# A change to a kernel

A Trainium2 kernel in raw Bass. Each change is traced through the code before it is run; then its result is given, and at the end why.

## The inputs

From the reference program:

~~~python
kernel_name = 'mk_decoder_preln_d1_seqx_r8_63d117'
~~~

The reference program's inputs, by name, type and shape:

~~~text
x: float32 [4, 512, 128]
ctx_1024: float32 [4, 77, 128]
L0_attn_wq: float32 [1024, 128]
L0_attn_wk: float32 [1024, 128]
L0_attn_wv: float32 [1024, 128]
L0_attn_wo: float32 [128, 1024]
L0_xattn_Wq: float32 [128, 128]
L0_xattn_bq: float32 [128]
L0_xattn_Wk: float32 [128, 128]
L0_xattn_bk: float32 [128]
L0_xattn_Wv: float32 [128, 128]
L0_xattn_bv: float32 [128]
L0_xattn_Wo: float32 [128, 128]
L0_xattn_bo: float32 [128]
L0_xattn_raw_thresholds: float32 [16, 1, 1]
L0_ffn_router_w: float32 [8, 128]
L0_ffn_experts_bias: float32 [8]
L0_ffn_w1: float32 [8, 128, 256]
L0_ffn_w3: float32 [8, 128, 256]
L0_ffn_w2: float32 [8, 256, 128]
L0_ffn_sw1: float32 [1, 128, 256]
L0_ffn_sw3: float32 [1, 128, 256]
L0_ffn_sw2: float32 [1, 256, 128]
~~~

## The kernel

This version passes the check below. Parts that the changes do not touch are left out, as marked.

~~~python
from contextlib import ExitStack
import concourse.bass as bass
from concourse import mybir
F32 = mybir.dt.float32
F32R = mybir.dt.float32r
U32 = mybir.dt.uint32
ALU = mybir.AluOpType
ACT = mybir.ActivationFunctionType
AX = mybir.AxisListType
P = 128
B, S, D = 4, 512, 128
NT = B * S // P
EPS = 1e-5
C, DH = 16, 64
GT = 32
POS = GT * C
HG = 8
PT = HG * GT
PARTS = B * S // PT
KB = POS // P
STEPS = HG * KB
LAG_ST, LAG_SM = 2, 8
XH, XD, XK = 16, 8, 77
XF = XH * XK
XC = (XF + P - 1) // P
XL = XF - (XC - 1) * P
E, HID = 8, 256
HC = (E + 1) * HID // P
def wait_for(eng, sem, count):
    if not (isinstance(count, int) and count <= 0):
        eng.wait_ge(sem, count)
class Chain:
    def __init__(self, eng, sem):
        self.eng, self.sem, self.count = eng, sem, 0
    def link(self, instruction):
        self.count += 1
        instruction.then_inc(self.sem, 1)
        return instruction
    def wait(self):
        self.eng.wait_ge(self.sem, self.count)
def normalize(dve, chain, x, stats, moments, rstd, work, xn, root_wanted, root_ready, xn_ready):
    for t in range(NT):
        chain.link(dve.bn_stats(stats[:, t, :], x[:, t, :]))
    chain.wait()
    for t in range(NT):
        chain.link(dve.bn_aggr(moments[:, t, :], stats[:, t, :]))
    chain.wait()
    var = work[:, 0, :]
    dve.tensor_scalar(var, moments[:, :, 1], EPS, None, ALU.add).then_inc(root_wanted, 1)
    dve.wait_ge(root_ready, 1)
    chain.link(dve.reciprocal(rstd[:, 0, :], work[:, 2, :]))
    chain.wait()
    chain.link(dve.tensor_tensor(work[:, 1, :], rstd[:, 0, :], rstd[:, 0, :], ALU.mult))
    chain.wait()
    chain.link(dve.tensor_tensor(work[:, 1, :], work[:, 1, :], var, ALU.mult))
    chain.wait()
    chain.link(dve.tensor_scalar(work[:, 1, :], work[:, 1, :], -0.5, 1.5, ALU.mult, ALU.add))
    chain.wait()
    chain.link(dve.tensor_tensor(rstd[:, 1, :], rstd[:, 0, :], work[:, 1, :], ALU.mult))
    chain.wait()
    for t in range(NT):
        last = dve.tensor_scalar(xn[:, t, :], x[:, t, :], moments[:, t, 0:1],
                                 rstd[:, 1, t:t + 1], ALU.subtract, ALU.mult)
    last.then_inc(xn_ready, 1)
def transpose_tokens(pe, xn, ident, banks, xn_ready, xnT_full, xnT_ready):
    pe.wait_ge(xn_ready, 1)
    for q in range(NT // 4):
        if q >= 2:
            pe.wait_ge(xnT_ready, q - 1)
        for i in range(4):
            last = pe.transpose(banks[:, q % 2, i * P:(i + 1) * P], xn[:, 4 * q + i, :], ident[:])
        last.then_inc(xnT_full, 1)
def round_tokens(act, banks, xnT_hi, xnT_full, xnT_hi_ready):
    for q in range(NT // 4):
        act.wait_ge(xnT_full, q + 1)
        act.activation(xnT_hi[:, q * 512:(q + 1) * 512], banks[:, q % 2, :], ACT.Copy).then_inc(xnT_hi_ready, 1)
def token_rests(dve, banks, xnT_hi, xnT_lo, xnT_hi_ready, xnT_ready):
    for q in range(NT // 4):
        cols = slice(q * 512, (q + 1) * 512)
        dve.wait_ge(xnT_hi_ready, q + 1)
        dve.tensor_tensor(xnT_lo[:, cols], banks[:, q % 2, :], xnT_hi[:, cols].bitcast(F32),
                          ALU.subtract).then_inc(xnT_ready, 1)
JOBS = {0: ("qk", 0), 1: ("qk", 1), 2: ("wo", 0), 3: ("wo", 1),
        **{s: ("qk", s - 2) for s in range(4, 18)},
        18: ("v", 0), 19: ("v", 1), 24: ("v", 2), 31: ("v", 3)}
def jobs_of(has_before, has_next):
    return {s: j for s, j in JOBS.items() if (has_before if j[0] == "wo" else has_next)}
FIRST_JOBS = [("qk", i) for i in range(C)] + [("v", i) for i in range(HG // 2)]
def jobs_before(part):
    return (part + 1) * len(FIRST_JOBS)
def self_attention(nc, sb, psum, sem, t):
    x = t["x"]
    xnT_hi, xnT_lo = sb("xnT_hi", [P, B * S], F32R), sb("xnT_lo", [P, B * S], F32R)
    w_hi = sb("wqk_hi", [P, 2, C, 2, DH], F32R)
    w_lo = sb("wqk_lo", [P, 2, C, 2, DH], F32R)
    wvT, woT = sb("wvT", [P, C * DH], F32), sb("woT", [P, C // 2, D], F32)
    qk = [sb(f"qk{s}", [P, 2, HG, C, GT], F32R) for s in range(2)]
    q_lo = [sb(f"q_lo{s}", [P, HG, C, GT], F32R) for s in range(2)]
    values = sb("values", [P, HG, KB, 2, DH], F32)
    probs = sb("probs", [P, 4, POS], F32)
    attn = sb("attn", [P, C // 2, PT], F32)
    diag = sb("diag", [P, 2, KB, P], F32R)
    neg_max = sb("neg_max", [P, 4, KB], F32)
    ln_sum, inv_sum = sb("ln_sum", [DH, POS], F32), sb("inv_sum", [DH, 2, POS], F32)
    x_part = sb("x_part", [P, PT], F32)
    ones_f, ones = sb("ones_f", [P, P], F32), sb("ones", [P, P], F32R)
    stats, moments = sb("stats", [P, NT, 6], F32), sb("moments", [P, NT, 2], F32)
    rstd, work = sb("rstd", [P, 2, NT], F32), sb("work", [P, 3, NT], F32)
    ident = t["ident"]
    w_raw = probs[:].rearrange("p a b -> p (a b)").rearrange("p (w c d) -> p w c d", w=2, c=C)
    xn = attn[:].rearrange("p a b -> p (a b)").rearrange("p (t d) -> p t d", t=NT)
    sc = psum("scores", [P, 2, POS], F32)
    st = psum("scoresT", [P, 2, POS], F32)
    ov = psum("out_and_sum", [P, 2, POS], F32)
    pj = psum("projected", [P, 2, POS], F32)
    x_loaded, w_loaded, wv_loaded = sem("x_loaded"), sem("w_loaded"), sem("wv_loaded")
    root_wanted, root_ready = sem("root_wanted"), sem("root_ready")
    dve_chain = sem("dve_chain")
    xn_ready, xnT_full, xnT_hi_ready, xnT_ready = sem("xn_ready"), sem("xnT_full"), sem("xnT_hi_ready"), sem("xnT_ready")
    w_hi_ready, w_ready, ones_ready = sem("w_hi_ready"), sem("w_ready"), sem("ones_ready")
    x_part_ready = sem("x_part_ready")
    job_full, hi_ready, qk_ready, v_ready = sem("job_full"), sem("hi_ready"), sem("qk_ready"), sem("v_ready")
    x_added = sem("x_added")
    sc_full, max_ready, diag_ready = sem("sc_full"), sem("max_ready"), sem("diag_ready")
    st_full, probs_ready = sem("st_full"), sem("probs_ready")
    ov_full, ln_ready, inv_ready, attn_ready = sem("ov_full"), sem("ln_ready"), sem("inv_ready"), sem("attn_ready")
    wo_full = sem("wo_full")
    def freed(job, part):
        kind, i = job
        if kind == "qk":
            return qk_ready, (part + 1) * C + i + 1
        if kind == "v":
            return v_ready, (part + 1) * (HG // 2) + i + 1
        return x_added, (part - 1) * 2 + i + 1
    def for_parts(eng, steps):
        steps(0, 0, False, True)
        with eng.Fori(0, (PARTS - 2) // 2) as r:
            steps(r * 2 + 1, 1, True, True)
            steps(r * 2 + 2, 0, True, True)
        steps(PARTS - 1, (PARTS - 1) % 2, True, False)
    with nc.Block() as block:
        @block.sync
        def _(sp):
            for q in range(4):
                sp.dma_start(x[:, 4 * q:4 * q + 4, :], t["x_in"][:, 4 * q:4 * q + 4, :]).then_inc(x_loaded, 16)
            sp.dma_start(ident[:], t["ident_in"]).then_inc(w_loaded, 16)
            sp.dma_start(w_raw[:, 0], t["wqT_in"]).then_inc(w_loaded, 16)
            sp.dma_start(w_raw[:, 1], t["wkT_in"]).then_inc(w_loaded, 16)
            sp.dma_start(wvT[:], t["wvT_in"]).then_inc(wv_loaded, 16)
            sp.dma_start(woT[:], t["woT_in"]).then_inc(wv_loaded, 16)
        @block.gpsimd
        def _(pool):
            pool.memset(ones_f[:], 1.0).then_inc(ones_ready, 1)
            pool.memset(values[:, :, :, 1, :], 1.0).then_inc(ones_ready, 1)
            pool.wait_ge(ones_ready, 2)
            pool.tensor_copy(ones[:], ones_f[:]).then_inc(ones_ready, 1)
            def part_of_x(part):
                at = bass.ds(part * PT, PT)
                pool.tensor_tensor(x_part[:], xnT_hi[:, at].bitcast(F32), xnT_lo[:, at].bitcast(F32),
                                   ALU.add).then_inc(x_part_ready, 1)
            def diagonal(g, gl):
                pool.wait_ge(max_ready, (g + 1) * KB)
                wait_for(pool, st_full, (g - 1) * KB)
                pool.tensor_tensor(diag[:, gl % 2], ident[:].rearrange("p (o d) -> p o d", o=1).broadcast_to([P, KB, P]),
                                   neg_max[:, gl % 4].rearrange("p (b o) -> p b o", o=1).broadcast_to([P, KB, P]),
                                   ALU.mult).then_inc(diag_ready, 1)
            def steps(part, slot, has_before, has_next):
                if has_next:
                    pool.wait_ge(v_ready, (part + 1) * (HG // 2))
                    part_of_x(part + 1)
                for gl in range(2, HG + 2 if has_next else HG):
                    diagonal(part * HG + gl, gl)
            pool.wait_ge(xnT_ready, 4)
            part_of_x(0)
            pool.wait_ge(w_loaded, 48)
            for g in range(2):
                diagonal(g, g)
            for_parts(pool, steps)
        @block.scalar
        def _(act):
            act.wait_ge(root_wanted, 1)
            act.activation(work[:, 2, :], work[:, 0, :], ACT.Sqrt).then_inc(root_ready, 1)
            act.wait_ge(w_loaded, 48)
            for w in range(2):
                act.activation(w_hi[:, w], w_raw[:, w].rearrange("p c (o d) -> p c o d", o=1).broadcast_to([P, C, 2, DH]),
                               ACT.Copy).then_inc(w_hi_ready, 1)
            round_tokens(act, pj, xnT_hi, xnT_full, xnT_hi_ready)
            def evacuate(job, slot, bank, part):
                kind, i = job
                if kind == "qk":
                    act.activation(qk[slot][:, :, :, i, :], pj[:, bank, :].rearrange("p (w g t) -> p w g t", w=2, g=HG),
                                   ACT.Copy).then_inc(hi_ready, 1)
                elif kind == "v":
                    act.activation(values[:, 2 * i:2 * i + 2, :, 0, :],
                                   pj[:, bank, :].rearrange("p (g b d) -> p g b d", g=2, b=KB),
                                   ACT.Copy).then_inc(v_ready, 1)
            def exponentials(m, ml):
                act.wait_ge(st_full, m + 1)
                act.activation(probs[:, ml % 4, :], st[:, ml % 2, :], ACT.Exp, scale=DH ** -0.5).then_inc(probs_ready, 1)
            def invert_sum(g, gl):
                act.wait_ge(ov_full, g + 1)
                act.activation(ln_sum[:], ov[DH:P, gl % 2, :], ACT.Ln).then_inc(ln_ready, 1)
                act.wait_ge(ln_ready, g + 1)
                act.activation(inv_sum[:, gl % 2, :], ln_sum[:], ACT.Exp, scale=-1.0).then_inc(inv_ready, 1)
            def steps(part, slot, has_before, has_next):
                jobs = jobs_of(has_before, has_next)
                order = list(jobs)
                for k in range(STEPS):
                    if k in jobs and jobs[k][0] != "wo":
                        act.wait_ge(job_full, jobs_before(part) + FIRST_JOBS.index(jobs[k]) + 1)
                        evacuate(jobs[k], 1 - slot, order.index(k) % 2, part)
                    if has_next or k + LAG_ST < STEPS:
                        exponentials(part * STEPS + k + LAG_ST, k + LAG_ST)
                    if k % KB == KB - 1:
                        invert_sum(part * HG + k // KB, k // KB)
            for n, job in enumerate(FIRST_JOBS):
                act.wait_ge(job_full, n + 1)
                evacuate(job, 0, n % 2, -1)
            for m in range(LAG_ST):
                exponentials(m, m)
            for_parts(act, steps)
        @block.vector
        def _(dve):
            chain = Chain(dve, dve_chain)
            dve.wait_ge(x_loaded, 64)
            normalize(dve, chain, x, stats, moments, rstd, work, xn, root_wanted, root_ready, xn_ready)
            for w in range(2):
                dve.wait_ge(w_hi_ready, w + 1)
                dve.tensor_tensor(w_lo[:, w], w_raw[:, w].rearrange("p c (o d) -> p c o d", o=1).broadcast_to([P, C, 2, DH]),
                                  w_hi[:, w].bitcast(F32), ALU.subtract).then_inc(w_ready, 1)
            token_rests(dve, pj, xnT_hi, xnT_lo, xnT_hi_ready, xnT_ready)
            def maximum(m, ml):
                dve.wait_ge(sc_full, m + 1)
                dve.tensor_reduce(neg_max[:, ml // KB % 4, ml % KB:ml % KB + 1], sc[:, ml % 2, :], AX.X, ALU.max,
                                  negate=True).then_inc(max_ready, 1)
            def rest(job, slot, bank, part):
                kind, i = job
                half = pj[:, bank, :].rearrange("p (w g t) -> p w g t", w=2, g=HG)
                if kind == "qk":
                    dve.wait_ge(hi_ready, (part + 1) * C + i + 1)
                    dve.tensor_tensor(q_lo[slot][:, :, i, :], half[:, 0], qk[slot][:, 0, :, i, :].bitcast(F32),
                                      ALU.subtract)
                    k_lo = qk[slot][DH:P, 1, :, i, :]
                    dve.tensor_tensor(k_lo, half[DH:P, 1], k_lo.bitcast(F32), ALU.subtract).then_inc(qk_ready, 1)
                elif kind == "wo":
                    dve.wait_ge(wo_full, (part - 1) * 2 + i + 1)
                    tile = bass.ds((part - 1) * 2 + i, 1)
                    dve.tensor_tensor(x[:, tile, :], x[:, tile, :], pj[:, bank, 0:D].rearrange("p (o d) -> p o d", o=1),
                                      ALU.add).then_inc(x_added, 1)
            def divide(g, gl):
                dve.wait_ge(inv_ready, g + 1)
                for odd in range(2):
                    view = lambda a: a.rearrange("p (c t) -> p c t", c=C)[:, odd::2, :]
                    out = dve.tensor_tensor(attn[DH * odd:DH * odd + DH, :, gl * GT:(gl + 1) * GT],
                                            view(ov[0:DH, gl % 2, :]), view(inv_sum[:, gl % 2, :]), ALU.mult)
                out.then_inc(attn_ready, 1)
            def steps(part, slot, has_before, has_next):
                jobs = jobs_of(has_before, has_next)
                order = list(jobs)
                for k in range(STEPS):
                    if has_next or k + LAG_SM < STEPS:
                        maximum(part * STEPS + k + LAG_SM, k + LAG_SM)
                    if k in jobs:
                        rest(jobs[k], 1 - slot, order.index(k) % 2, part)
                    if k % KB == KB - 1:
                        if k == KB - 1:
                            wait_for(dve, wo_full, part * 2)
                        divide(part * HG + k // KB, k // KB)
            for n, job in enumerate(FIRST_JOBS):
                rest(job, 0, n % 2, -1)
            for m in range(LAG_SM):
                maximum(m, m)
            for_parts(dve, steps)
            for i in range(2):
                rest(("wo", i), 0, i, PARTS)
        @block.tensor
        def _(pe):
            pe.wait_ge(w_loaded, 48)
            transpose_tokens(pe, xn, ident, pj, xn_ready, xnT_full, xnT_ready)
            def project(job, target, bank, free, part):
                kind, i = job
                if free is not None:
                    wait_for(pe, *free)
                if kind == "qk":
                    at = bass.ds(target * PT, PT)
                    for w in range(2):
                        out = pj[:, bank, w * PT:(w + 1) * PT]
                        hi = w_hi[:, w, i].rearrange("p o d -> p (o d)")
                        lo = w_lo[:, w, i].rearrange("p o d -> p (o d)")
                        pe.matmul(out, hi, xnT_hi[:, at], start=True, stop=False)
                        pe.matmul(out, hi, xnT_lo[:, at], start=False, stop=False)
                        last = pe.matmul(out, lo, xnT_hi[:, at], start=False, stop=True)
                elif kind == "v":
                    if i == 0:
                        pe.wait_ge(x_part_ready, target + 1)
                    wv = wvT[:].rearrange("p (b j d) -> p b j d", b=KB, j=4)
                    for e in range(2):
                        gl = 2 * i + e
                        for j in range(4):
                            last = pe.matmul(pj[GT * j:GT * j + GT, bank, e * 256:(e + 1) * 256],
                                             x_part[:, gl * GT:(gl + 1) * GT], wv[:, :, j, :], start=True, stop=True)
                else:
                    pe.wait_ge(attn_ready, (target + 1) * HG)
                    for c in range(C // 2):
                        last = pe.matmul(pj[:, bank, 0:D], attn[:, c, i * P:(i + 1) * P], woT[:, c, :],
                                         start=(c == 0), stop=(c == C // 2 - 1))
                    last.then_inc(wo_full, 1)
                    return
                last.then_inc(job_full, 1)
            def scores(m, ml, slot):
                b, g = ml % KB, ml // KB % HG
                wait_for(pe, max_ready, m - 1)
                flat = lambda w: qk[slot][:, w, g].rearrange("p c t -> p (c t)")
                pe.matmul(sc[:, ml % 2, :], flat(0)[:, b * P:(b + 1) * P], flat(1), start=True, stop=True)\
                  .then_inc(sc_full, 1)
            def weighted(m, ml, g):
                b, gl = ml % KB, ml // KB
                pe.wait_ge(probs_ready, m + 1)
                if b == 0:
                    wait_for(pe, attn_ready, g - 1)
                last = pe.matmul(ov[:, gl % 2, :], values[:, gl, b].rearrange("p o d -> p (o d)"),
                                 probs[:, ml % 4, :], start=(b == 0), stop=(b == KB - 1))
                if b == KB - 1:
                    last.then_inc(ov_full, 1)
            def scores_t_of(part, k, slot):
                b = k % KB
                g_of = k // KB % HG
                s = slot if k < STEPS else 1 - slot
                flat = lambda w: qk[s][:, w, g_of].rearrange("p c t -> p (c t)")
                keys = flat(1)[:, b * P:(b + 1) * P]
                out = st[:, k % 2, :]
                pe.matmul(out, keys, flat(0), start=True, stop=False)
                pe.matmul(out, keys, q_lo[s][:, g_of].rearrange("p c t -> p (c t)"), start=False, stop=False)
                if b == 0:
                    pe.wait_ge(diag_ready, part * HG + k // KB + 1)
                pe.matmul(out, ones[:], diag[:, k // KB % 2].rearrange("p b q -> p (b q)"), start=False, stop=True)\
                  .then_inc(st_full, 1)
            def steps(part, slot, has_before, has_next):
                jobs = jobs_of(has_before, has_next)
                order = list(jobs)
                for k in range(STEPS):
                    if k == 0:
                        pe.wait_ge(v_ready, (part + 1) * (HG // 2))
                    weighted(part * STEPS + k, k, part * HG + k // KB)
                    if has_next or k + LAG_ST < STEPS:
                        scores_t_of(part, k + LAG_ST, slot)
                    if has_next or k + LAG_SM < STEPS:
                        ahead = k + LAG_SM
                        if ahead == STEPS:
                            pe.wait_ge(qk_ready, (part + 2) * C)
                        scores(part * STEPS + ahead, ahead, slot if ahead < STEPS else 1 - slot)
                    if k in jobs:
                        n = order.index(k)
                        free = (freed(jobs[order[n - 2]], part) if n >= 2 else
                                freed(("v", HG // 2 - 2 + n), part - 1))
                        target = part - 1 if jobs[k][0] == "wo" else part + 1
                        project(jobs[k], target, n % 2, free, part)
            pe.wait_ge(w_ready, 2)
            pe.wait_ge(xnT_ready, 4)
            pe.wait_ge(wv_loaded, 32)
            for n, job in enumerate(FIRST_JOBS):
                project(job, 0, n % 2, freed(FIRST_JOBS[n - 2], -1) if n >= 2 else None, -1)
            pe.wait_ge(qk_ready, C)
            pe.wait_ge(ones_ready, 3)
            for m in range(LAG_SM):
                scores(m, m, 0)
# ... lines 367 to 371 left out
PREP = [("v", 0, (0,)), ("v", 1, (1,)), ("v", 2, (2,)), ("q", 0, (0,)), ("wo", 0, (1,)),
        ("max", 0, (0, 1, 2)), ("max", 1, (0, 1, 2)), ("max", 2, (0, 1, 2)), ("max", 3, (0, 1, 2)), ("turn", 0, (0,))]
V_CHUNKS = [range(0, 4), range(4, 8), range(8, XC)]
MAX_HEADS = [range(0, 6), range(6, 12), range(12, 16)]
# ... lines 376 to 378 left out
        for kind, i, banks in PREP:
# ... lines 380 to 386 left out
PLAN = prepare_plan()
def rows_of(j):
    return P if j < XC - 1 else XL
def cross_attention(nc, sb, psum, sem, t):
    x, ident = t["x"], t["ident"]
    xn = sb("xn2", [P, NT, D], F32)
    xnT_hi, xnT_lo = sb("xnT2_hi", [P, B * S], F32R), sb("xnT2_lo", [P, B * S], F32R)
    stats, moments = sb("stats2", [P, NT, 6], F32), sb("moments2", [P, NT, 2], F32)
    rstd, work = sb("rstd2", [P, 2, NT], F32), sb("work2", [P, 3, NT], F32)
# ... lines 396 to 419 left out
    ov, z = psum("out2", [P, S], F32), psum("sum2", [P, S], F32)
    w_in, c_in, h_in, rep_in = sem("xw_loaded"), sem("ctx_loaded"), sem("heads_loaded"), sem("rep_loaded")
    root_wanted, root_ready, dve_chain = sem("root_wanted2"), sem("root_ready2"), sem("dve_chain2")
    xn_ready, xnT_full, xnT_hi_ready, xnT_ready = sem("xn_ready2"), sem("xnT_full2"), sem("xnT_hi_ready2"), sem("xnT_ready2")
    w_hi_ready, w_ready, head_row_ready = sem("xw_hi_ready"), sem("xw_ready"), sem("head_row_ready")
# ... lines 425 to 435 left out
    with nc.Block() as block:
        @block.sync
        def _(sp):
            for dst, src in ((wqT, "xwqT_in"), (wkT, "xwkT_in"), (wvT, "xwvT_in"), (woT, "xwoT_in"), (bias, "xbias_in")):
                sp.dma_start(dst[:], t[src]).then_inc(w_in, 16)
            sp.dma_start(ctxT[:], t["ctxT_in"]).then_inc(c_in, 16)
            sp.dma_start(thr[:, 0:1], t["thr_in"]).then_inc(c_in, 16)
            sp.dma_start(head_row[:], t["head_row_in"]).then_inc(h_in, 16)
            sp.dma_start(head_col[:], t["head_col_in"]).then_inc(h_in, 16)
            sp.dma_start(bo[:], t["bo_in"].partition_broadcast(P)).then_inc(h_in, 16)
            sp.dma_start(own_head[:], t["own_head_in"]).then_inc(h_in, 16)
            for b in range(B):
                src = t["ctxT_in"][:, b, :].rearrange("p (o k) -> p o k", o=1).broadcast_to([P, XH, XK])
                sp.dma_start(ctx_rep[:, b, :].rearrange("p (h k) -> p h k", h=XH), src).then_inc(rep_in, 16)
        @block.gpsimd
        def _(pool):
            def keys(b, part):
                w, half = part // 2, slice(8 * (part % 2), 8 * (part % 2) + 8)
                src, dst = ((k_hi, keys_hi), (k_lo, keys_lo))[w]
                pool.tensor_tensor(dst[:, b % 2, half, :],
                                   src[:, b, :].bitcast(F32).rearrange("p (o k) -> p o k", o=1).broadcast_to([P, 8, XK]),
                                   head_col[:, half].rearrange("p (h o) -> p h o", o=1).broadcast_to([P, 8, XK]),
                                   ALU.mult).then_inc(keys_ready, 1)
            pool.wait_ge(h_in, 64)
            pool.wait_ge(k_split, 1)
            for part in range(4):
                keys(0, part)
            pool.wait_ge(xn_ready, 1)
            pool.tensor_tensor(x[:], x[:], bo[:].rearrange("p (o d) -> p o d", o=1).broadcast_to([P, NT, D]),
                               ALU.add).then_inc(bo_added, 1)
            for b in range(B):
                for j in range(XC):
                    n, r = b * XC + j, rows_of(j)
                    if 1 <= j < 5 and b + 1 < B:
                        keys(b + 1, j - 1)
                    pool.wait_ge(e_ready, n + 1)
                    wait_for(pool, chunk_done, n - 2)
                    pool.tensor_tensor(p[0:r, n % 3], e[0:r, n % 3], mask[0:r, n % 3], ALU.mult).then_inc(p_ready, 1)
        @block.scalar
        def _(act):
            act.wait_ge(thr_done, 2)
            act.activation(thr[:, 3:4], thr[:, 2:3], ACT.Exp).then_inc(thr_step, 1)
            act.wait_ge(thr_step, 1)
            act.activation(thr[:, 4:5], thr[:, 3:4], ACT.Ln, bias=1.0).then_inc(thr_step, 1)
            act.wait_ge(root_wanted, 1)
            act.activation(work[:, 2, :], work[:, 0, :], ACT.Sqrt).then_inc(root_ready, 1)
            act.wait_ge(w_in, 80)
            act.activation(wq_hi[:], wqT[:], ACT.Copy).then_inc(w_hi_ready, 1)
            act.wait_ge(h_in, 64)
            act.activation(head_row_r[:], head_row[:], ACT.Copy).then_inc(head_row_ready, 1)
            act.wait_ge(k_ready, 1)
            act.activation(k_hi[:], k_all[:], ACT.Copy).then_inc(k_hi_ready, 1)
            act.wait_ge(setup_read, 1)
            round_tokens(act, pb, xnT_hi, xnT_full, xnT_hi_ready)
# ... lines 490 to 492 left out
            for round_ in range(-1, B):
                if round_ >= 0:
                    for j in range(XC):
# ... lines 496 to 499 left out
                        wait_for(act, p_ready, n - 2)
                        act.activation(e[0:r, n % 3], sc[0:r, n % 3], ACT.Exp, scale=XD ** -0.5).then_inc(e_ready, 1)
                    act.wait_ge(num_ready, round_ + 1)
                    act.activation(out_T[:], num[:], ACT.Identity, bias=bias[:, 2:3]).then_inc(outT_ready, 1)
# ... lines 504 to 506 left out
        def _(dve):
            chain = Chain(dve, dve_chain)
            dve.wait_ge(c_in, 32)
            chain.link(dve.tensor_scalar(thr[:, 1:2], thr[:, 0:1], -1.0, None, ALU.mult))
            dve.tensor_reduce(ctx_sum[:], ctxT[:], AX.X, ALU.add).then_inc(sum_ready, 1)
            chain.wait()
            dve.tensor_tensor(thr[:, 2:3], thr[:, 0:1], thr[:, 1:2], ALU.min).then_inc(thr_done, 1)
# ... lines 514 to 518 left out
            chain.wait()
            dve.tensor_scalar(thr[:, 0:1], thr[:, 1:2], XD ** 0.5, None, ALU.mult).then_inc(thr_done, 1)
            dve.wait_ge(first_full, 1)
            dve.wait_ge(w_in, 80)
            dve.tensor_scalar(k_all[:].rearrange("p b k -> p (b k)"), pb[:, 0, 0:B * XK], bias[:, 1:2], None,
                              ALU.add).then_inc(k_ready, 1)
            dve.tensor_copy(v_sum[:], pb[:, 1, 0:B])
            dve.wait_ge(w_hi_ready, 1)
            dve.tensor_tensor(wq_lo[:], wqT[:], wq_hi[:].bitcast(F32), ALU.subtract).then_inc(w_ready, 1)
            dve.wait_ge(k_ready, 1)
            dve.wait_ge(k_hi_ready, 1)
            dve.tensor_tensor(k_lo[:], k_all[:], k_hi[:].bitcast(F32), ALU.subtract).then_inc(k_split, 1)
            dve.wait_ge(thr_full, 1)
            dve.tensor_copy(thr_col[:, 0:XC - 1], pb[:, 2, 0:XC - 1])
# ... lines 533 to 563 left out
            def finish(b):
# ... lines 565 to 570 left out
                dve.scalar_tensor_tensor(out=num[:], in0=none[:], scalar=v_sum[:, b:b + 1], in1=ov[:],
                                         op0=ALU.mult, op1=ALU.add).then_inc(group_read, 1)
                chain.wait()
                chain.link(dve.reciprocal(inv[:], total[:]))
                chain.wait()
                dve.wait_ge(group_read, b + 1)
                dve.tensor_tensor(num[:], num[:], inv[:], ALU.mult).then_inc(num_ready, 1)
            for n, kind, i, b, banks, _ in prep_of(-1):
                read(n, kind, i, b, banks)
# ... lines 580 to 660 left out
            def weighted(b, j):
                n, r = b * XC + j, rows_of(j)
                pe.wait_ge(p_ready, n + 1)
                if j == 0:
                    wait_for(pe, group_read, b)
                pe.matmul(ov[:], vals[0:r, b % 2, j, :], p[0:r, n % 3, :], start=(j == 0), stop=(j == XC - 1))
                last = pe.matmul(z[:], own_head[0:r, j, :], p[0:r, n % 3, :], start=(j == 0), stop=(j == XC - 1))
                last.then_inc(chunk_done, 1)
# ... lines 669 to 685 left out
def mixture(nc, sb, psum, sem, t):
    x, ident = t["x"], t["ident"]
    xn = sb("xn3", [P, NT, D], F32)
    xnT_hi, xnT_lo = sb("xnT3_hi", [P, B * S], F32R), sb("xnT3_lo", [P, B * S], F32R)
    stats, moments = sb("stats3", [P, NT, 6], F32), sb("moments3", [P, NT, 2], F32)
    rstd, work = sb("rstd3", [P, 2, NT], F32), sb("work3", [P, 3, NT], F32)
# ... lines 692 to 704 left out
    root_wanted, root_ready, dve_chain = sem("root_wanted3"), sem("root_ready3"), sem("dve_chain3")
    xn_ready, xnT_full, xnT_hi_ready, xnT_ready = sem("xn_ready3"), sem("xnT_full3"), sem("xnT_hi_ready3"), sem("xnT_ready3")
# ... lines 707 to 710 left out
    NE = E + 1
    with nc.Block() as block:
        @block.sync
        def _(sp):
            sp.dma_start(router[:], t["router_in"]).then_inc(router_in, 16)
            sp.dma_start(route_bias[:], t["route_bias_in"].partition_broadcast(P)).then_inc(router_in, 16)
            sp.dma_start(expert_no[:], t["expert_no_in"].partition_broadcast(P)).then_inc(router_in, 16)
            for w in range(2):
                sp.dma_start(up[:, 0:E, w, :], t[f"up{w}_in"]).then_inc(up_in, 16)
                sp.dma_start(up[:, E, w, :], t[f"shared{w}_in"]).then_inc(up_in, 16)
            sp.dma_start(down[:, 0:2 * E, :], t["down_in"]).then_inc(w_in, 16)
            sp.dma_start(down[:, 2 * E:HC, :], t["shared_down_in"]).then_inc(w_in, 16)
            with sp.Fori(0, B) as b:
                sp.wait_ge(y_added, (b + 1) * NE)
                sp.dma_start(t["out"][:, bass.ds(b * 4, 4), :], x[:, bass.ds(b * 4, 4), :]).then_inc(stored, 16)
            sp.wait_ge(stored, 16 * B)
        @block.gpsimd
        def _(pool):
            pass
        @block.scalar
        def _(act):
            act.wait_ge(root_wanted, 1)
            act.activation(work[:, 2, :], work[:, 0, :], ACT.Sqrt).then_inc(root_ready, 1)
            act.wait_ge(router_in, 48)
            act.activation(router_hi[:], router[:], ACT.Copy).then_inc(router_hi_ready, 1)
            act.wait_ge(up_in, 64)
            for n in range(NE):
                act.activation(up_hi[:, n], up[:, n], ACT.Copy).then_inc(up_hi_ready, 1)
            round_tokens(act, g, xnT_hi, xnT_full, xnT_hi_ready)
            act.wait_ge(gap_ready, 1)
            act.activation(gap_e[:, 0, :], gap[:], ACT.Exp).then_inc(gap_e_ready, 1)
            with act.Fori(0, B) as b:
                for c in range(HC):
                    n = b * HC + c
                    act.wait_ge(gu_full, n + 1)
                    act.activation(gate[:, c % 3, :], g[:, c % 3, :], ACT.Silu).then_inc(gate_ready, 1)
# ... lines 747 to 856 left out
def build(nc, t):
    with ExitStack() as all_:
        t["x"] = all_.enter_context(nc.sbuf_tensor("x_res", [P, NT, D], F32))
        t["ident"] = all_.enter_context(nc.sbuf_tensor("ident", [P, P], F32))
        for layer in (self_attention, cross_attention, mixture):
            with ExitStack() as own:
                layer(nc, lambda n, s, d: own.enter_context(nc.sbuf_tensor(n, s, d)),
                      lambda n, s, d: own.enter_context(nc.psum_tensor(n, s, d)),
                      lambda n: all_.enter_context(nc.semaphore(n)), t)
def kernel(**inputs):
# ... lines 867 to 869 left out
    def get(name):
        return np.asarray(inputs[name])
# ... lines 872 to 902 left out
    for name, a in arrays.items():
        a = np.ascontiguousarray(a)
        feeds[f"in_{name}"] = a
        t[f"{name}_in"] = nc.dram_tensor(f"in_{name}", a.shape, F32, kind="ExternalInput").ap()
    by_tile = "b (t p) d -> p (b t) d"
    t["x_in"] = t["x_in"].rearrange(by_tile, p=P)
    t["out"] = nc.dram_tensor("out", (B, S, D), F32, kind="ExternalOutput").ap().rearrange(by_tile, p=P)
# ... lines 910 to 913 left out
~~~

## The check

Each version is built for the chip and then run in the instruction-level simulator with its race detector on. The run must end, and the outputs must be finite and agree with the reference within bounds. A version can fail by a data race, a semaphore race, a deadlock, NaN or inf, wrong values, a read of memory that it has not written, or a refusal by the build. The simulator fills memory that was never written with NaN and refuses most reads of bytes that still belong to an earlier tile.

## Change 1, to the kernel above

~~~diff
--- before.py
+++ after.py
@@ -20,6 +20,7 @@
 KB = POS // P
 STEPS = HG * KB
 LAG_ST, LAG_SM = 2, 8
+VL = DH + 2
 XH, XD, XK = 16, 8, 77
 XF = XH * XK
 XC = (XF + P - 1) // P
@@ -38,7 +39,7 @@
         return instruction
     def wait(self):
         self.eng.wait_ge(self.sem, self.count)
-def normalize(dve, chain, x, stats, moments, rstd, work, xn, root_wanted, root_ready, xn_ready):
+def statistics(dve, chain, x, stats, moments, rstd, work, root_wanted, root_ready):
     for t in range(NT):
         chain.link(dve.bn_stats(stats[:, t, :], x[:, t, :]))
     chain.wait()
@@ -58,6 +59,8 @@
     chain.wait()
     chain.link(dve.tensor_tensor(rstd[:, 1, :], rstd[:, 0, :], work[:, 1, :], ALU.mult))
     chain.wait()
+def normalize(dve, chain, x, stats, moments, rstd, work, xn, root_wanted, root_ready, xn_ready):
+    statistics(dve, chain, x, stats, moments, rstd, work, root_wanted, root_ready)
     for t in range(NT):
         last = dve.tensor_scalar(xn[:, t, :], x[:, t, :], moments[:, t, 0:1],
                                  rstd[:, 1, t:t + 1], ALU.subtract, ALU.mult)
@@ -80,35 +83,38 @@
         dve.wait_ge(xnT_hi_ready, q + 1)
         dve.tensor_tensor(xnT_lo[:, cols], banks[:, q % 2, :], xnT_hi[:, cols].bitcast(F32),
                           ALU.subtract).then_inc(xnT_ready, 1)
-JOBS = {0: ("qk", 0), 1: ("qk", 1), 2: ("wo", 0), 3: ("wo", 1),
-        **{s: ("qk", s - 2) for s in range(4, 18)},
-        18: ("v", 0), 19: ("v", 1), 24: ("v", 2), 31: ("v", 3)}
+JOBS = {0: ("xt", 0), 1: ("xt", 1), 2: ("wo", 0), 3: ("wo", 1),
+        **{s: ("qk", s - 4) for s in range(4, 20)},
+        20: ("v", 0), 21: ("v", 1), 24: ("v", 2), 31: ("v", 3)}
+FIRST_JOBS = [j for j in JOBS.values() if j[0] != "wo"]
 def jobs_of(has_before, has_next):
     return {s: j for s, j in JOBS.items() if (has_before if j[0] == "wo" else has_next)}
-FIRST_JOBS = [("qk", i) for i in range(C)] + [("v", i) for i in range(HG // 2)]
 def jobs_before(part):
     return (part + 1) * len(FIRST_JOBS)
 def self_attention(nc, sb, psum, sem, t):
     x = t["x"]
-    xnT_hi, xnT_lo = sb("xnT_hi", [P, B * S], F32R), sb("xnT_lo", [P, B * S], F32R)
+    xn = sb("xn_part", [P, PT // P, D], F32)
+    xT_hi, xT_lo = sb("xT_hi", [P, PT], F32R), sb("xT_lo", [P, PT], F32R)
+    x_part = sb("x_part", [P, PT], F32)
     w_hi = sb("wqk_hi", [P, 2, C, 2, DH], F32R)
     w_lo = sb("wqk_lo", [P, 2, C, 2, DH], F32R)
     wvT, woT = sb("wvT", [P, C * DH], F32), sb("woT", [P, C // 2, D], F32)
     qk = [sb(f"qk{s}", [P, 2, HG, C, GT], F32R) for s in range(2)]
     q_lo = [sb(f"q_lo{s}", [P, HG, C, GT], F32R) for s in range(2)]
-    values = sb("values", [P, HG, KB, 2, DH], F32)
-    probs = sb("probs", [P, 4, POS], F32)
+    v_hi = sb("v_hi", [P, HG, KB, 2, DH], F32R)
+    v_lo = sb("v_lo", [P, HG, KB, VL], F32R)
+    probs = sb("probs", [P, 2, POS], F32)
+    p_hi, p_lo = sb("p_hi", [P, 3, POS], F32R), sb("p_lo", [P, 3, POS], F32R)
     attn = sb("attn", [P, C // 2, PT], F32)
     diag = sb("diag", [P, 2, KB, P], F32R)
     neg_max = sb("neg_max", [P, 4, KB], F32)
-    ln_sum, inv_sum = sb("ln_sum", [DH, POS], F32), sb("inv_sum", [DH, 2, POS], F32)
-    x_part = sb("x_part", [P, PT], F32)
-    ones_f, ones = sb("ones_f", [P, P], F32), sb("ones", [P, P], F32R)
+    turned, spread = sb("turned", [DH, POS], F32), sb("spread", [DH, POS], F32)
+    inv_sum = sb("inv_sum", [DH, POS // 32], F32)
+    ones = sb("ones", [P, P], F32R)
     stats, moments = sb("stats", [P, NT, 6], F32), sb("moments", [P, NT, 2], F32)
     rstd, work = sb("rstd", [P, 2, NT], F32), sb("work", [P, 3, NT], F32)
     ident = t["ident"]
-    w_raw = probs[:].rearrange("p a b -> p (a b)").rearrange("p (w c d) -> p w c d", w=2, c=C)
-    xn = attn[:].rearrange("p a b -> p (a b)").rearrange("p (t d) -> p t d", t=NT)
+    w_raw = attn[:].rearrange("p a b -> p (a b)").rearrange("p (w c d) -> p w c d", w=2, c=C)
     sc = psum("scores", [P, 2, POS], F32)
     st = psum("scoresT", [P, 2, POS], F32)
     ov = psum("out_and_sum", [P, 2, POS], F32)
@@ -116,17 +122,19 @@
     x_loaded, w_loaded, wv_loaded = sem("x_loaded"), sem("w_loaded"), sem("wv_loaded")
     root_wanted, root_ready = sem("root_wanted"), sem("root_ready")
     dve_chain = sem("dve_chain")
-    xn_ready, xnT_full, xnT_hi_ready, xnT_ready = sem("xn_ready"), sem("xnT_full"), sem("xnT_hi_ready"), sem("xnT_ready")
+    xn_ready, xT_hi_ready, xT_ready = sem("xn_ready"), sem("xT_hi_ready"), sem("xT_ready")
     w_hi_ready, w_ready, ones_ready = sem("w_hi_ready"), sem("w_ready"), sem("ones_ready")
     x_part_ready = sem("x_part_ready")
-    job_full, hi_ready, qk_ready, v_ready = sem("job_full"), sem("hi_ready"), sem("qk_ready"), sem("v_ready")
+    job_full, hi_ready, qk_ready, v_hi_ready, v_ready = sem("job_full"), sem("hi_ready"), sem("qk_ready"), sem("v_hi_ready"), sem("v_ready")
     x_added = sem("x_added")
     sc_full, max_ready, diag_ready = sem("sc_full"), sem("max_ready"), sem("diag_ready")
-    st_full, probs_ready = sem("st_full"), sem("probs_ready")
-    ov_full, ln_ready, inv_ready, attn_ready = sem("ov_full"), sem("ln_ready"), sem("inv_ready"), sem("attn_ready")
+    st_full, p_hi_ready, p_lo_ready = sem("st_full"), sem("p_hi_ready"), sem("p_lo_ready")
+    ov_full, div_step, inv_ready, attn_ready = sem("ov_full"), sem("div_step"), sem("inv_ready"), sem("attn_ready")
     wo_full = sem("wo_full")
     def freed(job, part):
         kind, i = job
+        if kind == "xt":
+            return xT_ready, (part + 1) * (PT // P) + i + 1
         if kind == "qk":
             return qk_ready, (part + 1) * C + i + 1
         if kind == "v":
@@ -150,14 +158,17 @@
             sp.dma_start(woT[:], t["woT_in"]).then_inc(wv_loaded, 16)
         @block.gpsimd
         def _(pool):
-            pool.memset(ones_f[:], 1.0).then_inc(ones_ready, 1)
-            pool.memset(values[:, :, :, 1, :], 1.0).then_inc(ones_ready, 1)
-            pool.wait_ge(ones_ready, 2)
-            pool.tensor_copy(ones[:], ones_f[:]).then_inc(ones_ready, 1)
-            def part_of_x(part):
-                at = bass.ds(part * PT, PT)
-                pool.tensor_tensor(x_part[:], xnT_hi[:, at].bitcast(F32), xnT_lo[:, at].bitcast(F32),
-                                   ALU.add).then_inc(x_part_ready, 1)
+            pool.memset(ones[:], 1.0).then_inc(ones_ready, 1)
+            pool.memset(v_hi[:, :, :, 1, :], 1.0).then_inc(ones_ready, 1)
+            pool.memset(v_lo[:, :, :, DH:VL], 0.0).then_inc(ones_ready, 1)
+            def whole_tokens(target):
+                pool.wait_ge(xT_ready, (target + 1) * (PT // P))
+                pool.tensor_tensor(x_part[:], xT_hi[:].bitcast(F32), xT_lo[:].bitcast(F32), ALU.add)\
+                    .then_inc(x_part_ready, 1)
+            def low_probs(m, ml):
+                pool.wait_ge(p_hi_ready, m + 1)
+                pool.tensor_tensor(p_lo[:, ml % 3], probs[:, ml % 2], p_hi[:, ml % 3].bitcast(F32),
+                                   ALU.subtract).then_inc(p_lo_ready, 1)
             def diagonal(g, gl):
                 pool.wait_ge(max_ready, (g + 1) * KB)
                 wait_for(pool, st_full, (g - 1) * KB)
@@ -165,16 +176,20 @@
                                    neg_max[:, gl % 4].rearrange("p (b o) -> p b o", o=1).broadcast_to([P, KB, P]),
                                    ALU.mult).then_inc(diag_ready, 1)
             def steps(part, slot, has_before, has_next):
-                if has_next:
-                    pool.wait_ge(v_ready, (part + 1) * (HG // 2))
-                    part_of_x(part + 1)
-                for gl in range(2, HG + 2 if has_next else HG):
-                    diagonal(part * HG + gl, gl)
-            pool.wait_ge(xnT_ready, 4)
-            part_of_x(0)
+                for k in range(STEPS):
+                    if has_next or k + LAG_ST < STEPS:
+                        low_probs(part * STEPS + k + LAG_ST, k + LAG_ST + slot * STEPS)
+                    if k == 2 and has_next:
+                        whole_tokens(part + 1)
+                    if k % KB == KB - 1 and (has_next or k + LAG_SM < STEPS):
+                        gl = (k + LAG_SM) // KB
+                        diagonal(part * HG + gl, gl)
+            whole_tokens(0)
             pool.wait_ge(w_loaded, 48)
             for g in range(2):
                 diagonal(g, g)
+            for m in range(LAG_ST):
+                low_probs(m, m)
             for_parts(pool, steps)
         @block.scalar
         def _(act):
@@ -184,24 +199,22 @@
             for w in range(2):
                 act.activation(w_hi[:, w], w_raw[:, w].rearrange("p c (o d) -> p c o d", o=1).broadcast_to([P, C, 2, DH]),
                                ACT.Copy).then_inc(w_hi_ready, 1)
-            round_tokens(act, pj, xnT_hi, xnT_full, xnT_hi_ready)
             def evacuate(job, slot, bank, part):
                 kind, i = job
-                if kind == "qk":
+                if kind == "xt":
+                    act.activation(xT_hi[:, i * P:(i + 1) * P], pj[:, bank, 0:P], ACT.Copy).then_inc(xT_hi_ready, 1)
+                elif kind == "qk":
                     act.activation(qk[slot][:, :, :, i, :], pj[:, bank, :].rearrange("p (w g t) -> p w g t", w=2, g=HG),
                                    ACT.Copy).then_inc(hi_ready, 1)
                 elif kind == "v":
-                    act.activation(values[:, 2 * i:2 * i + 2, :, 0, :],
+                    act.activation(v_hi[:, 2 * i:2 * i + 2, :, 0, :],
                                    pj[:, bank, :].rearrange("p (g b d) -> p g b d", g=2, b=KB),
-                                   ACT.Copy).then_inc(v_ready, 1)
+                                   ACT.Copy).then_inc(v_hi_ready, 1)
             def exponentials(m, ml):
                 act.wait_ge(st_full, m + 1)
-                act.activation(probs[:, ml % 4, :], st[:, ml % 2, :], ACT.Exp, scale=DH ** -0.5).then_inc(probs_ready, 1)
-            def invert_sum(g, gl):
-                act.wait_ge(ov_full, g + 1)
-                act.activation(ln_sum[:], ov[DH:P, gl % 2, :], ACT.Ln).then_inc(ln_ready, 1)
-                act.wait_ge(ln_ready, g + 1)
-                act.activation(inv_sum[:, gl % 2, :], ln_sum[:], ACT.Exp, scale=-1.0).then_inc(inv_ready, 1)
+                wait_for(act, p_lo_ready, m - 1)
+                act.activation(probs[:, ml % 2, :], st[:, ml % 2, :], ACT.Exp, scale=DH ** -0.5)
+                act.activation(p_hi[:, ml % 3, :], st[:, ml % 2, :], ACT.Exp, scale=DH ** -0.5).then_inc(p_hi_ready, 1)
             def steps(part, slot, has_before, has_next):
                 jobs = jobs_of(has_before, has_next)
                 order = list(jobs)
@@ -210,9 +223,7 @@
                         act.wait_ge(job_full, jobs_before(part) + FIRST_JOBS.index(jobs[k]) + 1)
                         evacuate(jobs[k], 1 - slot, order.index(k) % 2, part)
                     if has_next or k + LAG_ST < STEPS:
-                        exponentials(part * STEPS + k + LAG_ST, k + LAG_ST)
-                    if k % KB == KB - 1:
-                        invert_sum(part * HG + k // KB, k // KB)
+                        exponentials(part * STEPS + k + LAG_ST, k + LAG_ST + slot * STEPS)
             for n, job in enumerate(FIRST_JOBS):
                 act.wait_ge(job_full, n + 1)
                 evacuate(job, 0, n % 2, -1)
@@ -223,12 +234,19 @@
         def _(dve):
             chain = Chain(dve, dve_chain)
             dve.wait_ge(x_loaded, 64)
-            normalize(dve, chain, x, stats, moments, rstd, work, xn, root_wanted, root_ready, xn_ready)
+            statistics(dve, chain, x, stats, moments, rstd, work, root_wanted, root_ready)
+            def tokens(target):
+                for i in range(PT // P):
+                    tile = bass.ds(target * (PT // P) + i, 1)
+                    last = dve.tensor_scalar(xn[:, i, :], x[:, tile, :].rearrange("p o d -> p (o d)"),
+                                             moments[:, tile, 0:1].rearrange("p o e -> p (o e)"),
+                                             rstd[:, 1, tile], ALU.subtract, ALU.mult)
+                last.then_inc(xn_ready, 1)
+            tokens(0)
             for w in range(2):
                 dve.wait_ge(w_hi_ready, w + 1)
                 dve.tensor_tensor(w_lo[:, w], w_raw[:, w].rearrange("p c (o d) -> p c o d", o=1).broadcast_to([P, C, 2, DH]),
                                   w_hi[:, w].bitcast(F32), ALU.subtract).then_inc(w_ready, 1)
-            token_rests(dve, pj, xnT_hi, xnT_lo, xnT_hi_ready, xnT_ready)
             def maximum(m, ml):
                 dve.wait_ge(sc_full, m + 1)
                 dve.tensor_reduce(neg_max[:, ml // KB % 4, ml % KB:ml % KB + 1], sc[:, ml % 2, :], AX.X, ALU.max,
@@ -236,7 +254,19 @@
             def rest(job, slot, bank, part):
                 kind, i = job
                 half = pj[:, bank, :].rearrange("p (w g t) -> p w g t", w=2, g=HG)
-                if kind == "qk":
+                if kind == "xt":
+                    cols = slice(i * P, (i + 1) * P)
+                    dve.wait_ge(xT_hi_ready, (part + 1) * (PT // P) + i + 1)
+                    dve.tensor_tensor(xT_lo[:, cols], pj[:, bank, 0:P], xT_hi[:, cols].bitcast(F32),
+                                      ALU.subtract).then_inc(xT_ready, 1)
+                elif kind == "v":
+                    dve.wait_ge(v_hi_ready, (part + 1) * (HG // 2) + i + 1)
+                    flat = lambda a: a.rearrange("p g b d -> p (g b) d")
+                    dve.tensor_tensor(flat(v_lo[:, 2 * i:2 * i + 2, :, 0:DH]),
+                                      pj[:, bank, :].rearrange("p (n d) -> p n d", d=DH),
+                                      flat(v_hi[:, 2 * i:2 * i + 2, :, 0, :]).bitcast(F32),
+                                      ALU.subtract).then_inc(v_ready, 1)
+                elif kind == "qk":
                     dve.wait_ge(hi_ready, (part + 1) * C + i + 1)
                     dve.tensor_tensor(q_lo[slot][:, :, i, :], half[:, 0], qk[slot][:, 0, :, i, :].bitcast(F32),
                                       ALU.subtract)
@@ -247,49 +277,70 @@
                     tile = bass.ds((part - 1) * 2 + i, 1)
                     dve.tensor_tensor(x[:, tile, :], x[:, tile, :], pj[:, bank, 0:D].rearrange("p (o d) -> p o d", o=1),
                                       ALU.add).then_inc(x_added, 1)
-            def divide(g, gl):
+            def divide_first(g, gl):
+                done = g * 3
+                dve.wait_ge(ov_full, g + 1)
+                dve.transpose(turned[:], ov[DH:P, gl % 2, :]).then_inc(div_step, 1)
+                dve.wait_ge(div_step, done + 1)
+                dve.reciprocal(inv_sum[:], turned[:].rearrange("p (n r) -> p n r", r=32)[:, :, 0]).then_inc(div_step, 1)
+                dve.wait_ge(div_step, done + 2)
+                dve.tensor_copy(spread[:].rearrange("p (n r) -> p n r", r=32),
+                                inv_sum[:].rearrange("p (n o) -> p n o", o=1).broadcast_to([DH, POS // 32, 32]))\
+                   .then_inc(div_step, 1)
+            def divide_last(g, gl):
+                dve.wait_ge(div_step, g * 3 + 3)
+                dve.transpose(turned[:], spread[:]).then_inc(inv_ready, 1)
                 dve.wait_ge(inv_ready, g + 1)
                 for odd in range(2):
                     view = lambda a: a.rearrange("p (c t) -> p c t", c=C)[:, odd::2, :]
                     out = dve.tensor_tensor(attn[DH * odd:DH * odd + DH, :, gl * GT:(gl + 1) * GT],
-                                            view(ov[0:DH, gl % 2, :]), view(inv_sum[:, gl % 2, :]), ALU.mult)
+                                            view(ov[0:DH, gl % 2, :]), view(turned[:]), ALU.mult)
                 out.then_inc(attn_ready, 1)
             def steps(part, slot, has_before, has_next):
                 jobs = jobs_of(has_before, has_next)
                 order = list(jobs)
+                if has_next:
+                    tokens(part + 1)
                 for k in range(STEPS):
                     if has_next or k + LAG_SM < STEPS:
                         maximum(part * STEPS + k + LAG_SM, k + LAG_SM)
+                    if k % KB == 0 and (k > 0 or has_before):
+                        if k == KB:
+                            wait_for(dve, wo_full, part * 2)
+                        divide_last(part * HG + k // KB - 1, (k // KB - 1) % HG)
                     if k in jobs:
                         rest(jobs[k], 1 - slot, order.index(k) % 2, part)
                     if k % KB == KB - 1:
-                        if k == KB - 1:
-                            wait_for(dve, wo_full, part * 2)
-                        divide(part * HG + k // KB, k // KB)
+                        divide_first(part * HG + k // KB, k // KB)
             for n, job in enumerate(FIRST_JOBS):
                 rest(job, 0, n % 2, -1)
             for m in range(LAG_SM):
                 maximum(m, m)
             for_parts(dve, steps)
+            divide_last(PARTS * HG - 1, HG - 1)
             for i in range(2):
                 rest(("wo", i), 0, i, PARTS)
         @block.tensor
         def _(pe):
             pe.wait_ge(w_loaded, 48)
-            transpose_tokens(pe, xn, ident, pj, xn_ready, xnT_full, xnT_ready)
             def project(job, target, bank, free, part):
                 kind, i = job
                 if free is not None:
                     wait_for(pe, *free)
-                if kind == "qk":
-                    at = bass.ds(target * PT, PT)
+                if kind == "xt":
+                    pe.wait_ge(xn_ready, target + 1)
+                    last = pe.transpose(pj[:, bank, 0:P], xn[:, i, :], ident[:])
+                elif kind == "qk":
+                    if i == 0:
+                        pe.wait_ge(xT_ready, (target + 1) * (PT // P))
+                        pe.wait_ge(w_ready, 2)
                     for w in range(2):
                         out = pj[:, bank, w * PT:(w + 1) * PT]
                         hi = w_hi[:, w, i].rearrange("p o d -> p (o d)")
                         lo = w_lo[:, w, i].rearrange("p o d -> p (o d)")
-                        pe.matmul(out, hi, xnT_hi[:, at], start=True, stop=False)
-                        pe.matmul(out, hi, xnT_lo[:, at], start=False, stop=False)
-                        last = pe.matmul(out, lo, xnT_hi[:, at], start=False, stop=True)
+                        pe.matmul(out, hi, xT_hi[:], start=True, stop=False)
+                        pe.matmul(out, hi, xT_lo[:], start=False, stop=False)
+                        last = pe.matmul(out, lo, xT_hi[:], start=False, stop=True)
                 elif kind == "v":
                     if i == 0:
                         pe.wait_ge(x_part_ready, target + 1)
@@ -314,12 +365,15 @@
                 pe.matmul(sc[:, ml % 2, :], flat(0)[:, b * P:(b + 1) * P], flat(1), start=True, stop=True)\
                   .then_inc(sc_full, 1)
             def weighted(m, ml, g):
-                b, gl = ml % KB, ml // KB
-                pe.wait_ge(probs_ready, m + 1)
+                b, gl = ml % KB, ml // KB % HG
+                pe.wait_ge(p_hi_ready, m + 1)
                 if b == 0:
                     wait_for(pe, attn_ready, g - 1)
-                last = pe.matmul(ov[:, gl % 2, :], values[:, gl, b].rearrange("p o d -> p (o d)"),
-                                 probs[:, ml % 4, :], start=(b == 0), stop=(b == KB - 1))
+                hi = v_hi[:, gl, b].rearrange("p o d -> p (o d)")
+                pe.matmul(ov[:, gl % 2, :], hi, p_hi[:, ml % 3, :], start=(b == 0), stop=False)
+                pe.matmul(ov[0:VL, gl % 2, :], v_lo[:, gl, b], p_hi[:, ml % 3, :], start=False, stop=False)
+                pe.wait_ge(p_lo_ready, m + 1)
+                last = pe.matmul(ov[:, gl % 2, :], hi, p_lo[:, ml % 3, :], start=False, stop=(b == KB - 1))
                 if b == KB - 1:
                     last.then_inc(ov_full, 1)
             def scores_t_of(part, k, slot):
@@ -341,7 +395,7 @@
                 for k in range(STEPS):
                     if k == 0:
                         pe.wait_ge(v_ready, (part + 1) * (HG // 2))
-                    weighted(part * STEPS + k, k, part * HG + k // KB)
+                    weighted(part * STEPS + k, k + slot * STEPS, part * HG + k // KB)
                     if has_next or k + LAG_ST < STEPS:
                         scores_t_of(part, k + LAG_ST, slot)
                     if has_next or k + LAG_SM < STEPS:
@@ -355,8 +409,6 @@
                                 freed(("v", HG // 2 - 2 + n), part - 1))
                         target = part - 1 if jobs[k][0] == "wo" else part + 1
                         project(jobs[k], target, n % 2, free, part)
-            pe.wait_ge(w_ready, 2)
-            pe.wait_ge(xnT_ready, 4)
             pe.wait_ge(wv_loaded, 32)
             for n, job in enumerate(FIRST_JOBS):
                 project(job, 0, n % 2, freed(FIRST_JOBS[n - 2], -1) if n >= 2 else None, -1)
~~~

### Trace

1. Hunks in order.
 - `VL = DH + 2` = 66. `statistics` is split out of `normalize`.
 - `JOBS`: xt0, xt1 at 0, 1; wo at 2, 3; qk at 4..19; v at 20, 21, 24, 31. `FIRST_JOBS` has 22 entries.
 - Buffers: `xn_part`, `xT_hi`/`xT_lo` per part; `v_hi`, `v_lo`; `probs` 2 slots; `p_hi`, `p_lo` 3 slots; `turned`, `spread`, small `inv_sum`; `w_raw` moves onto `attn`.
 - Semaphores: `xT_*`, `v_hi_ready`, `p_hi_ready`, `p_lo_ready`, `div_step`. `freed` learns xt.
 - Pool: memsets into F32R, `whole_tokens`, `low_probs`, new `steps`.
 - ACT: xt evacuation, two Exps per step; `invert_sum` gone.
 - DVE: `tokens`, xt and v rests, `divide_first`/`divide_last`.
 - PE: xt transposes, three matmuls in `weighted`, `ml` now `k + slot * STEPS`.

2. Space, in bytes per partition. x 8192, ident 512, xn 1024, xT 2048, x_part 1024, w 32768, wvT 4096, woT 4096, qk 65536, q_lo 32768, v_hi 16384, v_lo 8448, probs 4096, p_hi and p_lo 12288, attn 8192, diag 4096, neg_max 64, turned and spread 4096, inv_sum 64, ones 512, stats to work 832. The sum is 211136, against about 208 KiB as the Trainium skill's SBUF page counts usable space. It fits by about 1,700. `w_raw` needs 2·16·64·4 = 8192 and attn has exactly that.

3. Startup order. Is `w_lo` written before qk0 reads it? `pe.wait_ge(w_ready, 2)` sits at `i == 0` of qk. Is attn overwritten while it still holds `w_raw`? DVE writes attn only in `divide_last`, behind its `ov_full` wait; PE raises `ov_full` after it has waited for `w_ready` 2 from DVE's own `w_lo` subtraction, which itself waited for `w_hi_ready`. No conflict there. The initial values of `ones`, `v_hi[..., 1, :]` and `v_lo[..., 64:66]` are covered by `ones_ready` 3, all the increments there are.

4. pj banks. In the first jobs, qk0 (n=2) waits `freed(("xt", 0), -1)` = xT_ready 1. In a middle part, xt0 waits v_ready part·4+3 and xt1 part·4+4, the last two v jobs. wo0 waits xT_ready (part+1)·2+1, which is xt0 of that part. `job_full` counts 22 per part and `FIRST_JOBS.index` follows the same order. The counts agree.

5. Token buffers. `tokens(part+1)` rewrites `xn` after DVE has passed `xT_hi_ready` for the previous pair, so both transposes were done. `x_part` is rewritten once `xT_ready` shows next-part transposes finished; PE completes matmuls in program order, so the earlier v3 reads are finished too. xT_hi is rewritten after the earlier v jobs, which waited for `x_part_ready`. Ordered.

6. Division. `turned[i, 32n+r]` holds the sum of column 32n+i; reciprocal over r=0 gives inv[i, n]; spread and the second 32×32 transpose return inv at column 32n+i on all rows. Each dependent read waits: div_step 3g+1, 3g+2, 3g+3, inv_ready g+1. For ov reuse, PE at group g wants attn_ready g−1, supplied by `divide_last(g-2)` at DVE step 4(g−1). No cycle appears. At k=4 the wait `wo_full, part * 2` guards attn's first columns from the wo reads at steps 2, 3.

7. `weighted`: the v_lo matmul writes ov[0:66], three quadrants whose bits the first matmul has set, so it adds. Rows 64 and 65 get zeros. Values of the next part: v0 at step 20 writes groups 0, 1 while group 5 is in use; v3 at 31 follows `weighted` of 31. Clean.

8. Three-slot ring. ACT writes `p_hi[:, ml % 3, :]` with ml = k + 2 + slot·32. Part 0 (slot 0) prologue and loop: m = 0..33, ml = 0..33. Part 1 (slot 1): m = 34..65, ml = 34..65, continuous. Part 2 is `steps(r * 2 + 2, 0, ...)`: at k=0, m = 66 but ml = 2. Does 64 divide by 3? No, 64 % 3 = 1, so the ring jumps. Slots written: m=63 → 0, m=64 → 1, m=65 → 65 % 3 = 2, m=66 → 2 % 3 = 2. Two consecutive steps use one slot.

9. Is the m=66 write ordered behind the m=65 reads? Pool's `low_probs(65)` reads `p_hi[:, 2]`. ACT's `exponentials(66)` does `wait_for(act, p_lo_ready, m - 1)`, that is 65, which proves only `low_probs(64)`. Its other wait is st_full 67: scoresT of 66 follows `weighted(64)` on PE, and that waits p_lo_ready 65, again not 66. scoresT of 66 has b=2, so no diag wait. The evacuation of xt0 before it needs xn_ready (DVE) and job_full; PE's `scores(72)` needs max_ready 71, also DVE. DVE waits on no Pool semaphore in this stretch, and PE's last diag wait, 17 at m=64, was met by a diagonal issued in part 1 at k=27, before `low_probs(61)`. Nothing orders Pool's read of `p_hi[:, 2]` for 65 before ACT's write for 66. This is a data race, in SBUF, at the first turn from slot 1 to slot 0.

10. The reader side there. `weighted(64, 0 + 0, 16)` reads `p_hi[:, 0]`, which holds m=63; the data of 64 lies in slot 1. `weighted(65, 1, ..)` reads slot 1, the data of 64. From m=66 on the slots agree again. So the first two key blocks of group 16 are multiplied with wrong probabilities, and likewise at parts 4 and 6. These values are finite but wrong. Slots of modulo 2 (`probs`, st) are unharmed, since 64 is even.

11. Other risks. The direct memset into F32R is new (formerly memset to F32 and a copy for `ones`). The Trainium skill does not say whether a builder rejects it; a small refusal risk stays. `dve.transpose` takes [64, 512] from PSUM at partition 64, whole 32-blocks, float32 to float32, one input: nothing illegal visible. The F32R matmul with 66 stationary columns raises no printed rule.

12. Weighing. The modulo-3 index breaks when the part's slot wraps from 1 to 0. It yields an unordered ACT write against a Pool read at m=66/65, and also wrong values at m=64 and 65. The values would be judged only at the end of the run, while the race detector works during it, so the race should be reported first. Forecast: failure by a data race on `p_hi`.

Verdict before the run: it fails with a data race (chance of passing: 3 in 100).

### Result

The version was refused by the build.

~~~text
AssertionError: memset: ap has dtype dt.float32r, which MEMSET cannot write (the compiler back end fails NEFF generation with NCC_IXCG864, an ISA check); memset a float32 bitcast of the access pattern instead, ap.bitcast(dt.float32), which fills it with the constant's float32 bits (a float32r matmul truncates the low 12 mantissa bits of whatever the tile holds)
  line 962, in kernel: build(nc, t)
  line 915, in build: layer(nc, lambda n, s, d: own.enter_context(nc.sbuf_tensor(n, s, d)),
  line 159, in self_attention: @block.gpsimd
  line 161, in _: pool.memset(ones[:], 1.0).then_inc(ones_ready, 1)
~~~

## Trying a fix

The message says that MEMSET cannot write dt.float32r, and it stops at `pool.memset(ones[:], 1.0)`, the first of three such writes. Change 1 dropped the F32 `ones_f` and its copy, and it also fills slices of `v_hi` and `v_lo`, both F32R. All three need an F32 bitcast; 1.0 and 0.0 have no low mantissa bits to lose. Steps 9 and 10 of the trace found a second fault behind this one: `ml % 3` jumps when a part of slot 0 follows one of slot 1. Four slots would add 4096 bytes where about 1,700 are free. Two slots follow the parity of m, and the present waits suffice: `st_full` m+1 comes after `weighted(m-2)` on PE, and `p_lo_ready` m-1 covers `low_probs(m-2)`.

~~~diff
--- before.py
+++ after.py
@@ -105,5 +105,5 @@
     v_lo = sb("v_lo", [P, HG, KB, VL], F32R)
     probs = sb("probs", [P, 2, POS], F32)
-    p_hi, p_lo = sb("p_hi", [P, 3, POS], F32R), sb("p_lo", [P, 3, POS], F32R)
+    p_hi, p_lo = sb("p_hi", [P, 2, POS], F32R), sb("p_lo", [P, 2, POS], F32R)
     attn = sb("attn", [P, C // 2, PT], F32)
     diag = sb("diag", [P, 2, KB, P], F32R)
@@ -159,7 +159,7 @@
         @block.gpsimd
         def _(pool):
-            pool.memset(ones[:], 1.0).then_inc(ones_ready, 1)
-            pool.memset(v_hi[:, :, :, 1, :], 1.0).then_inc(ones_ready, 1)
-            pool.memset(v_lo[:, :, :, DH:VL], 0.0).then_inc(ones_ready, 1)
+            pool.memset(ones[:].bitcast(F32), 1.0).then_inc(ones_ready, 1)
+            pool.memset(v_hi[:, :, :, 1, :].bitcast(F32), 1.0).then_inc(ones_ready, 1)
+            pool.memset(v_lo[:, :, :, DH:VL].bitcast(F32), 0.0).then_inc(ones_ready, 1)
             def whole_tokens(target):
                 pool.wait_ge(xT_ready, (target + 1) * (PT // P))
@@ -168,5 +168,5 @@
             def low_probs(m, ml):
                 pool.wait_ge(p_hi_ready, m + 1)
-                pool.tensor_tensor(p_lo[:, ml % 3], probs[:, ml % 2], p_hi[:, ml % 3].bitcast(F32),
+                pool.tensor_tensor(p_lo[:, ml % 2], probs[:, ml % 2], p_hi[:, ml % 2].bitcast(F32),
                                    ALU.subtract).then_inc(p_lo_ready, 1)
             def diagonal(g, gl):
@@ -215,5 +215,5 @@
                 wait_for(act, p_lo_ready, m - 1)
                 act.activation(probs[:, ml % 2, :], st[:, ml % 2, :], ACT.Exp, scale=DH ** -0.5)
-                act.activation(p_hi[:, ml % 3, :], st[:, ml % 2, :], ACT.Exp, scale=DH ** -0.5).then_inc(p_hi_ready, 1)
+                act.activation(p_hi[:, ml % 2, :], st[:, ml % 2, :], ACT.Exp, scale=DH ** -0.5).then_inc(p_hi_ready, 1)
             def steps(part, slot, has_before, has_next):
                 jobs = jobs_of(has_before, has_next)
@@ -371,8 +371,8 @@
                     wait_for(pe, attn_ready, g - 1)
                 hi = v_hi[:, gl, b].rearrange("p o d -> p (o d)")
-                pe.matmul(ov[:, gl % 2, :], hi, p_hi[:, ml % 3, :], start=(b == 0), stop=False)
-                pe.matmul(ov[0:VL, gl % 2, :], v_lo[:, gl, b], p_hi[:, ml % 3, :], start=False, stop=False)
+                pe.matmul(ov[:, gl % 2, :], hi, p_hi[:, ml % 2, :], start=(b == 0), stop=False)
+                pe.matmul(ov[0:VL, gl % 2, :], v_lo[:, gl, b], p_hi[:, ml % 2, :], start=False, stop=False)
                 pe.wait_ge(p_lo_ready, m + 1)
-                last = pe.matmul(ov[:, gl % 2, :], hi, p_lo[:, ml % 3, :], start=False, stop=(b == KB - 1))
+                last = pe.matmul(ov[:, gl % 2, :], hi, p_lo[:, ml % 2, :], start=False, stop=(b == KB - 1))
                 if b == KB - 1:
                     last.then_inc(ov_full, 1)
~~~

The bitcasts make all three memset outputs float32, and `ones_ready` still reaches 3. With two slots, 64 steps per loop turn keep the parity, so writer and readers name the same slot, and the space total falls by 4096 bytes to 207040. No wait is added, so no new cycle arises. The remaining risk is a fault in parts never yet built: the DVE transposes from PSUM, the register-held slices in `tokens`, or the 66-row matmul. A pass is likelier than not. Chance of passing: 76 in 100.

The patched version failed with a data race.

~~~text
RaceCondition: Single-core race (core 0)
WRITE(turned) without proper synchronization with prior op READ(turned) which is DVE instruction #1001, but this WRITE is only synchronized with DVE instructions through #1000.
Prior Instruction I-3029 : DVE TensorTensor wait:S[inv_ready]>=62 out=[dt.float32@attn_set+160:[[2048, 64], [256, 8], [1, 32]]] in=[dt.float32@out_and_sum_set+512:[[1024, 64], [64, 8], [1, 32]], dt.float32@turned_set:[[512, 64], [64, 8], [1, 32]]] op=AluOpType.mult 
Current Instruction I-3032 : DVE StreamTranspose wait:S[ov_full]>=63 out=[dt.float32@turned_set:[[512, 64], [1, 512]]] in=[dt.float32@out_and_sum_set+65536:[[1024, 64], [1, 512]]]  update:S[div_step]++1
~~~

### A second try, on top of the first

The first try's two faults no longer show: the build passes, and the run reaches the last part, where another fault that they hid appears. The message names the read of `turned` by the `odd` = 0 multiply of `divide_last(61)` (`inv_ready` >= 62, DVE #1001) and the write by the transpose of `divide_first(62)` (`ov_full` >= 63), synchronized only through #1000. Both are on DVE, with no wait for the multiply between them. In earlier groups a later `maximum`, through `max_ready`, PE and `sc_full`, can supply that order. Group 62 starts at k = 24 of the last part, where `k + LAG_SM < STEPS` ends the maxima, and PE needs only `attn_ready` 61. The transpose needs `attn_ready` g, which the second multiply of `divide_last(g-1)` supplies; group 63 needs it too.

~~~diff
--- before.py
+++ after.py
@@ -280,4 +280,5 @@
             def divide_first(g, gl):
                 done = g * 3
+                wait_for(dve, attn_ready, g)
                 dve.wait_ge(ov_full, g + 1)
                 dve.transpose(turned[:], ov[DH:P, gl % 2, :]).then_inc(div_step, 1)
~~~

Before `divide_first(g)` DVE has issued `divide_last(g-1)`, so `attn_ready` g always arrives and no deadlock is added; at g = 0 `wait_for` skips the wait. The next increment follows the wait in DVE order. `spread` and `inv_sum` are already covered by `inv_ready` and `div_step`. Only the tail of the last part and the unchanged later layers remain unseen, along with the final comparison of values, so a pass is likely. Chance of passing: 88 in 100.

The patched version passed the check.

The last run confirms both patches together: the F32 bitcasts, two slots for `p_hi` and `p_lo`, and the `attn_ready` wait; the patched version was not run on a chip. The bitcasts and the slot change were only run together; the `attn_ready` wait is the one line by which the last run differs from the run that raced. The patch cures the fault for the check. It gives up the third slots, which the present waits left without use. The wait runs for every group but group 0, where `wait_for` skips it, though only groups 62 and 63 lack the later `maximum`; a second buffer for `turned` would be another place to mend.

## Why change 1 failed

The rule that decides the case comes from the message: MEMSET may not write an access pattern whose dtype is float32r, because the back end would fail NEFF generation on an ISA check. The assertion is raised while `build` traces `self_attention`, so no schedule matters.

The original kernel was protected by its types. It filled `ones_f`, an F32 tensor, and made `ones` from it with `pool.tensor_copy`; its other memset went to `values`, also F32.

The second run adds a rule of order: the check wants the last read of a buffer to be synchronized before its next write, even when both are on DVE. The original `divide` had no `turned`; it read `inv_sum`, which ACT wrote. With `turned`, the reader and the next writer are both on DVE, and the `maximum` steps in between supplied the order only until they ran out.

On a chip. The build refuses this version, so no program exists and nothing reaches a chip.

The trace in hindsight. Step 11 had the first cause in hand: "The direct memset into F32R is new". It kept only "a small refusal risk", and step 12 dropped that from the ranking. The removed pair of `pool.memset(ones_f[:], 1.0)` and `pool.tensor_copy(ones[:], ones_f[:])` was a printed sign: a second tensor and a copy served only to fill an F32R tensor. Step 3 counted `ones_ready` but did not ask whether the three writes were legal. A refusal by the build comes before any race.

The race of steps 8 to 10 was never run, since the first try removed it together with the refusal. Its arithmetic holds on a recount: m=65 (`ml` = 65) and m=66 (`ml` = 2) both use slot 2, because 64 is not a multiple of 3. The patched version takes modulus 2, which divides 64.

Step 6 checked that "Each dependent read waits" and followed the reuse of `ov`, but not the rewriting of `turned`. That was the race the second run showed.

Step 9 has one false order. In part 1 at k=27 the pool body runs `low_probs` for 61 first and the diagonal after it, so that diagonal stands before `low_probs(62)`. The conclusion is unaffected.

To carry over. When a change replaces a float32 memset plus copy by a memset straight into a float32r tensor, check the dtype of the memset's access pattern first, since the build refuses float32r there before any ordering question arises. Then check each rewrite of a scratch buffer against its last read, also on one engine and in the last part, where other steps have stopped.
